# A change to a kernel

A Trainium2 kernel in Tile for eight cores. Each change is traced through the code before it is run; then its result is given, and at the end why.

## The inputs

From the reference program:

~~~python
kernel_name = 'mk_flamingo_gated_d1_seqx_r8_6c934b'
~~~

The reference program's inputs, by name, type and shape, before any split over the cores:

~~~text
x: bfloat16 [16, 128, 256]
ctx_2048: bfloat16 [16, 128, 256]
mask_Bx1x2048_fk1: bfloat16 [16, 1, 256]
g_xattn: bfloat16 [1]
g_ffn: bfloat16 [1]
L0_xattn_Wq: bfloat16 [128, 128]
L0_xattn_bq: bfloat16 [128]
L0_xattn_Wk: bfloat16 [128, 128]
L0_xattn_bk: bfloat16 [128]
L0_xattn_Wv: bfloat16 [128, 128]
L0_xattn_bv: bfloat16 [128]
L0_ffn_W_gate: bfloat16 [16, 256]
L0_ffn_W_qkv: bfloat16 [768, 256]
~~~

## The kernel

This version passes the check below.

~~~python
import math
from concourse import mybir
from concourse.masks import make_identity
F32 = mybir.dt.float32
BF16 = mybir.dt.bfloat16
U32 = mybir.dt.uint32
ALU = mybir.AluOpType
ACTF = mybir.ActivationFunctionType
AX = mybir.AxisListType
ENG = mybir.EngineType
CORES = ("core_a", "core_b", "hbm")
def input_shard_spec():
    return {
        "x": (CORES, None, None),
        "ctx_2048": (CORES, None, None),
        "mask_Bx1x2048_fk1": (CORES, None, None),
    }
def kernel(tc, ins, outs):
    nc = tc.nc
    out = outs[0]
    x, ctx, msk = ins["x"], ins["ctx_2048"], ins["mask_Bx1x2048_fk1"]
    with (
        tc.sbuf_pool(name="const", bufs=1) as cp,
        tc.sbuf_pool(name="work", bufs=2) as wp,
        tc.sbuf_pool(name="probs", bufs=4) as pp,
        tc.psum_pool(name="ps_s", bufs=2) as ps_s,
        tc.psum_pool(name="ps_o", bufs=2) as ps_o,
        tc.psum_pool(name="ps_m", bufs=2) as ps_m,
    ):
        sched = tc.manual_schedule(engines={ENG.PE, ENG.Activation, ENG.DVE, ENG.Pool, ENG.SP})
        sched.__enter__()
        x_sb = cp.tile([128, 2, 256], BF16, name="x_sb")
        c_sb = cp.tile([128, 2, 256], BF16, name="c_sb")
        w3 = cp.tile([128, 3, 128], BF16, name="w3")
        wqkv = cp.tile([128, 6, 256], BF16, name="wqkv")
        wg = cp.tile([16, 256], BF16, name="wg")
        bvrow = cp.tile([1, 128], BF16, name="bvrow")
        cbf = cp.tile([128, 8], BF16, name="cbf")
        ident = cp.tile([128, 128], BF16, name="ident")
        def col(ap):
            return ap.rearrange("(p a) -> p a", a=1)
        with nc.allow_non_contiguous_dma(reason="columns"):
            nc.sync.dma_start(out=x_sb[:, 0, :], in_=x[0])
            nc.scalar.dma_start(out=w3[:, 1, :], in_=ins["L0_xattn_Wk"][:, :])
            nc.scalar.dma_start(out=c_sb[:, 0, :], in_=ctx[0])
            nc.sync.dma_start(out=w3[:, 0, :], in_=ins["L0_xattn_Wq"][:, :])
            nc.sync.dma_start(out=cbf[:, 0:1], in_=col(ins["L0_xattn_bk"][:]))
            nc.sync.dma_start(out=cbf[:, 1:2], in_=col(ins["L0_xattn_bq"][:]))
            nc.scalar.preload_act_table_set("natural_log_exp_and_others")
            nc.sync.dma_start(out=w3[:, 2, :], in_=ins["L0_xattn_Wv"][:, :])
            nc.sync.dma_start(out=cbf[:, 2:6], in_=msk[:, :, :].rearrange("b a (s p) -> p (b a s)", p=128))
            nc.sync.dma_start(out=bvrow[0:1], in_=ins["L0_xattn_bv"][:].rearrange("(a f) -> a f", a=1))
            nc.sync.dma_start(out=c_sb[:, 1, :], in_=ctx[1])
            nc.sync.dma_start(out=x_sb[:, 1, :], in_=x[1])
            nc.sync.dma_start(out=cbf[:, 6:7], in_=col(ins["g_xattn"][:]).to_broadcast([128, 1]))
            nc.sync.dma_start(out=cbf[:, 7:8], in_=col(ins["g_ffn"][:]).to_broadcast([128, 1]))
            nc.sync.dma_start(out=wqkv[:], in_=ins["L0_ffn_W_qkv"][:, :].rearrange("(i p) c -> p i c", p=128))
            nc.sync.dma_start(out=wg[:], in_=ins["L0_ffn_W_gate"][:, :])
        make_identity(nc, ident[:])
        ones = cp.tile([1, 128], BF16, name="ones")
        nc.vector.memset(ones[:], 1.0)
        eps = cp.tile([128, 1], F32, name="eps")
        nc.vector.memset(eps[:], 1e-5)
        half = cp.tile([128, 1], F32, name="half")
        nc.vector.memset(half[:], -0.5)
        mcol = cp.tile([128, 1], BF16, name="mcol")
        nc.vector.memset(mcol[:], 1.0 / 256)
        def band(name, width, n):
            groups = 128 // (width * n)
            sel = cp.tile([128, n, groups], F32, name=name + "_s")
            nc.gpsimd.memset(sel[:], 1.0)
            for base, cm in ((0, 1), (width - 1, -1)):
                nc.gpsimd.affine_select(
                    out=sel[:], in_=sel[:], compare_op=ALU.is_ge, fill=0.0, base=base,
                    pattern=[[-width * cm, n], [-width * n * cm, groups]], channel_multiplier=cm,
                )
            m = cp.tile([128, n], F32, name=name)
            nc.vector.tensor_reduce(out=m[:], in_=sel[:], axis=AX.X, op=ALU.add)
            return m
        jmask = band("jmask", 8, 4)
        vmask = band("vmask", 16, 2)
        neg = cp.tile([128, 128], BF16, name="neg")
        nc.gpsimd.memset(neg[:], 0.0)
        nc.gpsimd.affine_select(
            out=neg[:], in_=neg[:], compare_op=ALU.is_ge, fill=-1.0e30, base=0,
            pattern=[[1, 128]], channel_multiplier=-1,
        )
        iota16 = cp.tile([128, 16], F32, name="iota16")
        nc.gpsimd.iota(iota16[:], pattern=[[1, 16]], base=0, channel_multiplier=0,
                       allow_small_or_imprecise_dtypes=True)
        vsh = [cp.tile([128, 17], BF16, name=f"vsh{b}") for b in range(2)]
        for b in range(2):
            nc.gpsimd.memset(vsh[b][:], 1.0)
        xn = cp.tile([128, 2, 256], BF16, name="xn")
        q_sb = cp.tile([128, 2, 256], BF16, name="q_sb")
        km = cp.tile([128, 4, 2, 256], BF16, name="km")
        vT = cp.tile([128, 2, 2, 16, 9], BF16, name="vT")
        w3T = cp.tile([128, 3, 128], BF16, name="w3T")
        cols = cp.tile([128, 8], F32, name="cols")
        kbias = cp.tile([128, 4], F32, name="kbias")
        gt = cp.tile([128, 2], F32, name="gt")
        tmg = cp.tile([128, 4], F32, name="tmg")
        xt_in = cp.tile([128, 2, 2, 128], BF16, name="xt_in")
        def bn(b):
            st = cp.tile([128, 6], F32, name=f"st{b}")
            mv = cp.tile([128, 2], F32, name=f"mv{b}")
            nc.vector.bn_stats(out=st[:], in_=x_sb[:, b, :])
            nc.vector.bn_aggr(out=mv[:], in_=st[:])
            return mv
        def normed(b, mv, rs):
            nc.vector.tensor_scalar(out=xn[:, b, :], in0=x_sb[:, b, :], scalar1=mv[:, 0:1], scalar2=rs[:],
                                    op0=ALU.subtract, op1=ALU.mult)
        mv0 = bn(0)
        ln0 = cp.tile([128, 1], F32, name="ln0")
        rs0 = cp.tile([128, 1], F32, name="rs0")
        nc.scalar.activation(out=ln0[:], in_=mv0[:, 1:2], func=ACTF.Ln, bias=eps[:])
        nc.scalar.activation(out=rs0[:], in_=ln0[:], func=ACTF.Exp, scale=-0.5)
        pw = ps_m.tile([128, 3, 128], BF16, tag="m", name="pw")
        nc.tensor.transpose(pw[:, 1, :], w3[:, 1, :], ident[:])
        nc.vector.tensor_copy(w3T[:, 1, :], pw[:, 1, :])
        nc.tensor.transpose(pw[:, 0, :], w3[:, 0, :], ident[:])
        nc.vector.tensor_copy(w3T[:, 0, :], pw[:, 0, :])
        pk0 = ps_o.tile([128, 256], F32, tag="o", name="pk0")
        nc.tensor.matmul(pk0[:], lhsT=w3T[:, 1, :], rhs=c_sb[:, 0, :], start=True, stop=True)
        normed(0, mv0, rs0)
        nc.vector.tensor_copy(cols[:, 0:2], cbf[:, 0:2])
        nc.vector.tensor_scalar(out=kbias[:], in0=jmask[:], scalar1=cols[:, 0:1], scalar2=None, op0=ALU.mult)
        pq0 = ps_o.tile([128, 256], F32, tag="o", name="pq0")
        nc.tensor.matmul(pq0[:], lhsT=w3T[:, 0, :], rhs=xn[:, 0, :], start=True, stop=True)
        nc.vector.tensor_scalar(out=km[:, 0, 0, :], in0=pk0[:], scalar1=cols[:, 0:1], scalar2=jmask[:, 0:1],
                                op0=ALU.add, op1=ALU.mult)
        nc.vector.tensor_scalar(out=q_sb[:, 0, :], in0=pq0[:], scalar1=cols[:, 1:2], scalar2=None, op0=ALU.add)
        for j in range(1, 4):
            nc.scalar.activation(out=km[:, j, 0, :], in_=pk0[:], func=ACTF.Identity, bias=kbias[:, j : j + 1],
                                 scale=jmask[:, j : j + 1])
        def v_weights():
            nc.tensor.transpose(pw[:, 2, :], w3[:, 2, :], ident[:])
            nc.vector.tensor_copy(w3T[:, 2, :], pw[:, 2, :])
            nc.vector.tensor_copy(cols[:, 2:8], cbf[:, 2:8])
        def v_project(b):
            pv = ps_m.tile([128, 2, 128], F32, tag="m", name="pv")
            for s in range(2):
                nc.tensor.matmul(pv[:, s, :], lhsT=c_sb[:, b, 128 * s : 128 * s + 128], rhs=w3T[:, 2, :],
                                 start=True, stop=False)
                nc.tensor.matmul(pv[:, s, :], lhsT=ones[0:1, 0:128], rhs=bvrow[0:1, :], start=False, stop=True)
            for s in range(2):
                mc = cols[:, 2 + 2 * b + s : 3 + 2 * b + s]
                nc.vector.tensor_scalar(out=vT[:, b, s, :, 0:8], in0=pv[:, s, :].rearrange("p (h d) -> p h d", d=8),
                                        scalar1=mc, scalar2=None, op0=ALU.mult)
                nc.gpsimd.tensor_copy(vT[:, b, s, :, 8], mc.to_broadcast([128, 16]))
        def gates():
            nc.scalar.activation(out=gt[:], in_=cols[:, 6:8], func=ACTF.Exp, scale=2.0)
            nc.vector.tensor_scalar(out=gt[:], in0=gt[:], scalar1=1.0, scalar2=None, op0=ALU.add)
            nc.vector.reciprocal(gt[:], gt[:])
            nc.vector.tensor_scalar(out=gt[:], in0=gt[:], scalar1=-2.0, scalar2=1.0, op0=ALU.mult, op1=ALU.add)
            nc.vector.tensor_scalar(out=tmg[:], in0=cols[:, 2:6], scalar1=gt[:, 0:1], scalar2=None, op0=ALU.mult)
        rs1 = cp.tile([128, 1], F32, name="rs1")
        def norm1():
            mv1 = bn(1)
            ve = cp.tile([128, 1], F32, name="ve")
            nc.vector.tensor_scalar(out=ve[:], in0=mv1[:, 1:2], scalar1=1e-5, scalar2=None, op0=ALU.add)
            nc.gpsimd.tensor_tensor(out=rs1[:], in0=ve[:], in1=half[:], op=ALU.pow)
            return mv1
        def qk1(mv1):
            normed(1, mv1, rs1)
            pk = ps_m.tile([128, 256], F32, tag="m", name="pk1")
            nc.tensor.matmul(pk[:], lhsT=w3T[:, 1, :], rhs=c_sb[:, 1, :], start=True, stop=True)
            pq = ps_m.tile([128, 256], F32, tag="m", name="pq1")
            nc.tensor.matmul(pq[:], lhsT=w3T[:, 0, :], rhs=xn[:, 1, :], start=True, stop=True)
            for j in range(4):
                nc.vector.tensor_scalar(out=km[:, j, 1, :], in0=pk[:], scalar1=cols[:, 0:1], scalar2=jmask[:, j : j + 1],
                                        op0=ALU.add, op1=ALU.mult)
            nc.vector.tensor_scalar(out=q_sb[:, 1, :], in0=pq[:], scalar1=cols[:, 1:2], scalar2=None, op0=ALU.add)
        def x_transposes():
            pt = ps_m.tile([128, 2, 2, 128], BF16, tag="m", name="ptx")
            for b in range(2):
                for ct in range(2):
                    nc.tensor.transpose(pt[:, b, ct, :], x_sb[:, b, 128 * ct : 128 * ct + 128], ident[:])
            nc.vector.tensor_copy(xt_in[:], pt[:])
        wT = cp.tile([128, 2, 785], BF16, name="wT")
        ws = cp.tile([128, 6], F32, name="ws")
        wgs = cp.tile([16, 1], F32, name="wgs")
        wc = cp.tile([128, 6, 256], BF16, name="wc")
        wgc = cp.tile([16, 256], BF16, name="wgc")
        def fw_sums(a):
            nc.vector.tensor_reduce(out=ws[:, 2 * a : 2 * a + 2], in_=wqkv[:, 2 * a : 2 * a + 2, :], axis=AX.X, op=ALU.add)
            nc.vector.tensor_scalar(out=ws[:, 2 * a : 2 * a + 2], in0=ws[:, 2 * a : 2 * a + 2], scalar1=-1.0 / 256,
                                    scalar2=None, op0=ALU.mult)
            if a == 0:
                nc.vector.tensor_reduce(out=wgs[:], in_=wg[:], axis=AX.X, op=ALU.add)
                nc.vector.tensor_scalar(out=wgs[:], in0=wgs[:], scalar1=-1.0 / 256, scalar2=None, op0=ALU.mult)
                nc.gpsimd.tensor_scalar(out=wgc[:], in0=wg[:], scalar1=wgs[:], scalar2=None, op0=ALU.add)
                nc.vector.memset(wT[:, :, 784:785], 1.0 / 256)
            for i in (2 * a, 2 * a + 1):
                nc.gpsimd.tensor_scalar(out=wc[:, i, :], in0=wqkv[:, i, :], scalar1=ws[:, i : i + 1], scalar2=None,
                                        op0=ALU.add)
        def fw_transposes(ct):
            pt = ps_m.tile([128, 1024], BF16, tag="m", name="pt")
            for i in range(6):
                nc.tensor.transpose(pt[:, 128 * i : 128 * i + 128], wc[:, i, 128 * ct : 128 * ct + 128], ident[:])
            nc.tensor.transpose(pt[:, 768:784], wgc[:, 128 * ct : 128 * ct + 128], ident[0:16, 0:16])
            nc.vector.tensor_copy(wT[:, ct, 0:256].rearrange("p (f g e) -> p f g e", f=2, g=4),
                                  pt[:, 0:256].rearrange("p (g f e) -> p f g e", f=2, g=4))
            nc.vector.tensor_copy(wT[:, ct, 256:768].rearrange("p (a d h) -> p a d h", a=2, d=16),
                                  pt[:, 256:768].rearrange("p (a h d) -> p a d h", a=2, d=16))
            nc.vector.tensor_copy(wT[:, ct, 768:784], pt[:, 768:784])
        every = [cp.tile([128, 8, 256], BF16, name=f"every{b}") for b in range(2)]
        mine = [cp.tile([128, 256], BF16, name=f"mine{b}") for b in range(2)]
        class Box:
            pass
        units = []
        for b in range(2):
            for pr in range(2):
                for j in range(4):
                    u = Box()
                    u.b, u.pr, u.j = b, pr, j
                    units.append(u)
        po = {}
        at = [cp.tile([128, 2, 16, 8], BF16, name=f"at{b}") for b in range(2)]
        xT = [cp.tile([128, 2, 128], BF16, name=f"xT{b}") for b in range(2)]
        def scores(u):
            u.sc = ps_s.tile([128, 2, 512], F32, tag="s", name="sc")
            for s in range(2):
                for gi in range(2):
                    g = 2 * u.pr + gi
                    nc.tensor.matmul(
                        u.sc[:, gi, 256 * s : 256 * s + 256],
                        lhsT=km[32 * g : 32 * g + 32, u.j, u.b, 128 * s : 128 * s + 128],
                        rhs=q_sb[32 * g : 32 * g + 32, u.b, :], start=True, stop=True,
                    )
        def expo(u):
            u.p = pp.tile([128, 2, 2, 256], BF16, tag="p", name="p")
            nc.scalar.activation(out=u.p[:].rearrange("p g s t -> p (g s t)"),
                                 in_=u.sc[:].rearrange("p g f -> p (g f)"),
                                 func=ACTF.Exp, scale=1.0 / math.sqrt(8.0))
        def values(u):
            if u.j == 0:
                po[u.b, u.pr] = ps_o.tile([128, 2, 8, 9], F32, tag="o", name="po")
            o = po[u.b, u.pr]
            for gi in range(2):
                hl = 4 * gi + u.j
                for tt in range(2):
                    for s in range(2):
                        nc.tensor.matmul(
                            o[:, tt, hl, :], lhsT=u.p[:, gi, s, 128 * tt : 128 * tt + 128],
                            rhs=vT[:, u.b, s, 8 * u.pr + hl, :], start=(s == 0), stop=(s == 1),
                        )
            if u.j == 3:
                rc = wp.tile([128, 2, 8], F32, tag="rc", name="rc")
                hs = slice(8 * u.pr, 8 * u.pr + 8)
                nc.vector.reciprocal(rc[:], o[:, :, :, 8])
                nc.vector.tensor_tensor(out=rc[:], in0=rc[:],
                                        in1=tmg[:, 2 * u.b : 2 * u.b + 2].unsqueeze(2).to_broadcast([128, 2, 8]), op=ALU.mult)
                nc.vector.tensor_tensor(out=at[u.b][:, :, hs, :], in0=o[:, :, :, 0:8],
                                        in1=rc[:].unsqueeze(3).to_broadcast([128, 2, 8, 8]), op=ALU.mult)
                cs = slice(64 * u.pr, 64 * u.pr + 64)
                nc.vector.tensor_tensor(out=xT[u.b][:, :, cs], in0=at[u.b][:, :, hs, :].rearrange("p t h d -> p t (h d)"),
                                        in1=xt_in[:, u.b, :, cs], op=ALU.add)
        ff = [Box(), Box()]
        def f_gate(b):
            f = ff[b]
            sq = cp.tile([128, 2, 128], BF16, name=f"sq{b}")
            if b == 1:
                nc.scalar.activation(out=sq[:], in_=xT[b][:], func=ACTF.Square)
            else:
                nc.gpsimd.tensor_tensor(out=sq[:], in0=xT[b][:], in1=xT[b][:], op=ALU.mult)
            f.pg = ps_m.tile([128, 18], F32, tag="m", name="pg")
            for ct in range(2):
                nc.tensor.matmul(f.pg[:, 0:17], lhsT=xT[b][:, ct, :], rhs=wT[:, ct, 768:785], start=(ct == 0), stop=(ct == 1))
            f.pkv = ps_o.tile([128, 2, 16, 16], F32, tag="o", name="pkv")
            def kv(a):
                for ct in range(2):
                    nc.tensor.matmul(f.pkv[:, a].rearrange("p d h -> p (d h)"), lhsT=xT[b][:, ct, :],
                                     rhs=wT[:, ct, 256 + 256 * a : 512 + 256 * a], start=(ct == 0), stop=(ct == 1))
            kv(0)
            for ct in range(2):
                nc.tensor.matmul(f.pg[:, 17:18], lhsT=sq[:, ct, :], rhs=mcol[:], start=(ct == 0), stop=(ct == 1))
            f.pq = ps_m.tile([128, 256], F32, tag="m", name="pqn")
            for ct in range(2):
                nc.tensor.matmul(f.pq[:], lhsT=xT[b][:, ct, :], rhs=wT[:, ct, 0:256], start=(ct == 0), stop=(ct == 1))
            kv(1)
        def f_pick(b):
            f = ff[b]
            m8 = cp.tile([128, 8], F32, name=f"m8{b}")
            nc.vector.max(out=m8[:], in_=f.pg[:, 0:16])
            i8 = cp.tile([128, 8], U32, name=f"i8{b}")
            nc.vector.max_index(out=i8[:], in_max=m8[:], in_values=f.pg[:, 0:16])
            f.ind = cp.tile([128, 16], BF16, name=f"ind{b}")
            nc.vector.tensor_scalar(out=f.ind[:], in0=iota16[:], scalar1=i8[:, 0:1], scalar2=None, op0=ALU.is_equal)
            st = cp.tile([128, 2], F32, name=f"s2{b}")
            nc.vector.tensor_copy(st[:], f.pg[:, 16:18])
            nv = cp.tile([128, 1], F32, name=f"nv{b}")
            nc.vector.scalar_tensor_tensor(out=nv[:], in0=st[:, 0:1], scalar=st[:, 0:1], in1=st[:, 1:2],
                                           op0=ALU.mult, op1=ALU.subtract)
            ln = cp.tile([128, 1], F32, name=f"lnf{b}")
            f.rs = cp.tile([128, 1], F32, name=f"rsf{b}")
            nc.scalar.activation(out=ln[:], in_=nv[:], func=ACTF.Ln, bias=eps[:], scale=-1.0)
            nc.scalar.activation(out=f.rs[:], in_=ln[:], func=ACTF.Exp, scale=-0.5)
            qn = cp.tile([128, 256], BF16, name=f"qn{b}")
            f.qn = qn
            if b == 1:
                nc.scalar.copy(qn[:], f.pq[:])
            indb = f.ind[:].unsqueeze(1).to_broadcast([128, 16, 16])
            f.indb = indb
            ksel = cp.tile([128, 16, 16], BF16, name=f"ksel{b}")
            ks = cp.tile([128, 16], BF16, name=f"ks{b}")
            nc.vector.tensor_tensor(out=ksel[:], in0=f.pkv[:, 0], in1=indb, op=ALU.mult)
            with nc.allow_low_precision(reason="one nonzero term"):
                nc.vector.tensor_reduce(out=ks[:], in_=ksel[:], axis=AX.X, op=ALU.add)
            ksr = cp.tile([128, 8, 16], BF16, name=f"ksr{b}")
            nc.vector.tensor_copy(ksr[:], ks[:].unsqueeze(1).to_broadcast([128, 8, 16]))
            f.ksr = ksr
            f.dr = cp.tile([128, 128], BF16, name=f"dr{b}")
            nc.vector.tensor_scalar(out=f.dr[:], in0=ident[:], scalar1=f.rs[:], scalar2=None, op0=ALU.mult)
            if b == 0:
                nc.vector.tensor_copy(qn[:], f.pq[:])
            f.m8 = m8
        def f_heads(b):
            f = ff[b]
            pks = ps_m.tile([128, 128], BF16, tag="m", name="pks")
            nc.tensor.transpose(pks[:], f.ksr[:].rearrange("p r d -> p (r d)"), ident[:])
            f.ksT = cp.tile([128, 128], BF16, name=f"ksT{b}")
            nc.vector.tensor_copy(f.ksT[:], pks[:])
            pqT = ps_m.tile([128, 2, 128], F32, tag="m", name="pqT")
            for hf in range(2):
                nc.tensor.matmul(pqT[:, hf, :], lhsT=f.qn[:, 128 * hf : 128 * hf + 128], rhs=f.dr[:], start=True, stop=True)
            f.qT = cp.tile([128, 2, 2, 128], BF16, name=f"qT{b}")
            for v in range(2):
                if b == 1 and v == 1:
                    nc.scalar.activation(out=f.qT[:, v], in_=pqT[:], func=ACTF.Copy, scale=vmask[:, v : v + 1])
                else:
                    nc.vector.tensor_scalar(out=f.qT[:, v], in0=pqT[:], scalar1=vmask[:, v : v + 1], scalar2=None,
                                            op0=ALU.mult)
            f.rs4 = cp.tile([128, 1], F32, name=f"rs4{b}")
            nc.vector.tensor_scalar(out=f.rs4[:], in0=f.rs[:], scalar1=0.25, scalar2=None, op0=ALU.mult)
            f.ng = cp.tile([128, 1], F32, name=f"ng{b}")
            nc.vector.tensor_scalar(out=f.ng[:], in0=f.m8[:, 0:1], scalar1=-1.0, scalar2=f.rs[:], op0=ALU.mult, op1=ALU.mult)
        def f_share(b):
            f = ff[b]
            eg = cp.tile([128, 16], F32, name=f"eg{b}")
            se = cp.tile([128, 1], F32, name=f"se{b}")
            nc.scalar.activation(out=eg[:], in_=f.lg[:], func=ACTF.Exp, bias=f.ng[:], scale=f.rs[:], accum_out=se[:])
            vsel = cp.tile([128, 16, 16], F32, name=f"vsel{b}")
            vs = cp.tile([128, 16], F32, name=f"vs{b}")
            nc.vector.tensor_tensor(out=vsel[:], in0=f.pkv[:, 1], in1=f.indb, op=ALU.mult)
            nc.vector.tensor_reduce(out=vs[:], in_=vsel[:], axis=AX.X, op=ALU.add)
            t1 = cp.tile([128, 1], F32, name=f"t1{b}")
            nc.vector.reciprocal(t1[:], se[:])
            nc.vector.tensor_scalar(out=t1[:], in0=t1[:], scalar1=f.rs[:], scalar2=gt[:, 1:2], op0=ALU.mult, op1=ALU.mult)
            nc.vector.tensor_scalar(out=vsh[b][:, 0:16], in0=vs[:], scalar1=t1[:], scalar2=None, op0=ALU.mult)
        def f_save(b):
            f = ff[b]
            f.lg = cp.tile([128, 16], F32, name=f"lgs{b}")
            nc.vector.tensor_copy(f.lg[:], f.pg[:, 0:16])
        def f_residual(b):
            f = ff[b]
            px = ps_m.tile([128, 256], F32, tag="m", name="px")
            for tt in range(2):
                nc.tensor.matmul(px[:, 128 * tt : 128 * tt + 128], lhsT=at[b][:, tt].rearrange("p h d -> p (h d)"),
                                 rhs=ident[:], start=True, stop=True)
            f.x1 = cp.tile([128, 256], F32, name=f"x1{b}")
            nc.vector.tensor_tensor(out=f.x1[:], in0=px[:], in1=x_sb[:, b, :], op=ALU.add)
        def f_scores(b, u):
            f = ff[b]
            f.sc = ps_s.tile([128, 2, 512], F32, tag="s", name="sf")
            for gi in range(2):
                nc.tensor.matmul(f.sc[:, gi, :], lhsT=ident[:],
                                 rhs=neg[:].unsqueeze(1).to_broadcast([128, 4, 128]), start=True, stop=True)
            for v in range(2):
                for gi in range(2):
                    g = 2 * u + gi
                    nc.tensor.matmul(f.sc[:, gi, 256 * v : 256 * v + 256],
                                     lhsT=f.ksT[32 * g : 32 * g + 32, :],
                                     rhs=f.qT[32 * g : 32 * g + 32, v].rearrange("p a q -> p (a q)"),
                                     start=False, stop=True, skip_group_check=True)
            return f.sc
        def f_exp(b, sc):
            f = ff[b]
            p = pp.tile([128, 2, 2, 2, 128], BF16, tag="p", name="pf")
            nc.scalar.activation(out=p[:].rearrange("p g v a q -> p (g v a q)"),
                                 in_=sc[:].rearrange("p g f -> p (g f)"), func=ACTF.Exp, scale=f.rs4[:])
            return p
        def f_values(b, u, p):
            f = ff[b]
            py = ps_o.tile([128, 8, 17], F32, tag="o", name="py")
            for gi in range(2):
                for hf in range(2):
                    for v in range(2):
                        hl = 4 * gi + 2 * hf + v
                        nc.tensor.matmul(py[:, hl, :], lhsT=p[:, gi, v, hf, :], rhs=vsh[b][:], start=True, stop=True)
            ry = wp.tile([128, 8], F32, tag="ry", name="ry")
            nc.vector.reciprocal(ry[:], py[:, :, 16])
            y = wp.tile([128, 8, 16], F32, tag="y", name="y")
            nc.vector.tensor_tensor(out=y[:], in0=py[:, :, 0:16], in1=ry[:].unsqueeze(2).to_broadcast([128, 8, 16]),
                                    op=ALU.mult)
            cs = slice(128 * u, 128 * u + 128)
            nc.vector.tensor_tensor(out=mine[b][:, cs], in0=f.x1[:, cs], in1=y[:].rearrange("p h d -> p (h d)"), op=ALU.add)
        def gather(b):
            with tc.collective(replica_groups=[list(range(8))], shared_outs=[every[b][:]], sems=1) as cc:
                (recv,) = cc.sems
                inc = cc.remote_dma_broadcast_einops(every[b][:], mine[b][:], remote_sem=recv, repeat="R p f -> S p R f")
                cc.wait_inc(recv, inc, acquire=[every[b][:]])
            nc.sync.dma_start(out=out[:, :, :].rearrange("(r k) p f -> k p r f", k=2)[b], in_=every[b][:])
        box = Box()
        def do_norm1():
            box.mv1 = norm1()
        after = {
            0: [v_weights, lambda: v_project(0)],
            1: [gates, do_norm1],
            2: [lambda: v_project(1), lambda: qk1(box.mv1)],
            3: [x_transposes, lambda: fw_sums(0)],
            4: [lambda: fw_sums(1)],
            5: [lambda: fw_sums(2)],
            7: [lambda: fw_transposes(0)],
            8: [lambda: fw_transposes(1)],
            9: [lambda: f_gate(0)],
            10: [lambda: f_save(0), lambda: f_pick(0)],
            11: [lambda: f_heads(0)],
            12: [lambda: f_share(0), lambda: f_residual(0)],
        }
        n = len(units)
        scores(units[0])
        for i in range(n):
            if i + 1 < n:
                scores(units[i + 1])
            expo(units[i])
            if i > 0:
                values(units[i - 1])
            for fn in after.get(i, ()):
                fn()
        s00 = f_scores(0, 0)
        p00 = f_exp(0, s00)
        values(units[n - 1])
        f_gate(1)
        s01 = f_scores(0, 1)
        f_save(1)
        f_pick(1)
        f_heads(1)
        p01 = f_exp(0, s01)
        f_values(0, 0, p00)
        s10 = f_scores(1, 0)
        p10 = f_exp(1, s10)
        s11 = f_scores(1, 1)
        f_share(1)
        f_values(0, 1, p01)
        p11 = f_exp(1, s11)
        f_residual(1)
        f_values(1, 0, p10)
        f_values(1, 1, p11)
        sched.__exit__(None, None, None)
        gather(0)
        gather(1)
~~~

## The check

Each version is built for the chip and then run in the instruction-level simulator with its race detector on. The run must end, and the outputs must be finite and agree with the reference within bounds. A version can fail by a data race, a semaphore race, a deadlock, NaN or inf, wrong values, a read of memory that it has not written, or a refusal by the build. The simulator fills memory that was never written with NaN and refuses most reads of bytes that still belong to an earlier tile. Tile gives a tile its slot at its first write; tiles of one tag take their slots in the order in which the code first writes them, while other ready work may be reordered; a deadlock over slots is found when the kernel is built.

## Change 1, to the kernel above

~~~diff
--- before.py
+++ after.py
@@ -161,15 +161,18 @@
             nc.vector.tensor_scalar(out=ve[:], in0=mv1[:, 1:2], scalar1=1e-5, scalar2=None, op0=ALU.add)
             nc.gpsimd.tensor_tensor(out=rs1[:], in0=ve[:], in1=half[:], op=ALU.pow)
             return mv1
-        def qk1(mv1):
-            normed(1, mv1, rs1)
+        k1 = cp.tile([128, 256], BF16, name="k1")
+        def keys1():
             pk = ps_m.tile([128, 256], F32, tag="m", name="pk1")
             nc.tensor.matmul(pk[:], lhsT=w3T[:, 1, :], rhs=c_sb[:, 1, :], start=True, stop=True)
+            nc.vector.tensor_scalar(out=k1[:], in0=pk[:], scalar1=cols[:, 0:1], scalar2=None, op0=ALU.add)
+            for j in range(4):
+                nc.gpsimd.tensor_scalar(out=km[:, j, 1, :], in0=k1[:], scalar1=jmask[:, j : j + 1], scalar2=None,
+                                        op0=ALU.mult)
+        def queries1(mv1):
+            normed(1, mv1, rs1)
             pq = ps_m.tile([128, 256], F32, tag="m", name="pq1")
             nc.tensor.matmul(pq[:], lhsT=w3T[:, 0, :], rhs=xn[:, 1, :], start=True, stop=True)
-            for j in range(4):
-                nc.vector.tensor_scalar(out=km[:, j, 1, :], in0=pk[:], scalar1=cols[:, 0:1], scalar2=jmask[:, j : j + 1],
-                                        op0=ALU.add, op1=ALU.mult)
             nc.vector.tensor_scalar(out=q_sb[:, 1, :], in0=pq[:], scalar1=cols[:, 1:2], scalar2=None, op0=ALU.add)
         def x_transposes():
             pt = ps_m.tile([128, 2, 2, 128], BF16, tag="m", name="ptx")
@@ -183,17 +186,17 @@
         wc = cp.tile([128, 6, 256], BF16, name="wc")
         wgc = cp.tile([16, 256], BF16, name="wgc")
         def fw_sums(a):
-            nc.vector.tensor_reduce(out=ws[:, 2 * a : 2 * a + 2], in_=wqkv[:, 2 * a : 2 * a + 2, :], axis=AX.X, op=ALU.add)
-            nc.vector.tensor_scalar(out=ws[:, 2 * a : 2 * a + 2], in0=ws[:, 2 * a : 2 * a + 2], scalar1=-1.0 / 256,
-                                    scalar2=None, op0=ALU.mult)
+            sl = slice(2 * a, 2 * a + 2)
+            nc.vector.tensor_reduce(out=ws[:, sl], in_=wqkv[:, sl, :], axis=AX.X, op=ALU.add)
+            nc.vector.tensor_scalar(out=ws[:, sl], in0=ws[:, sl], scalar1=-1.0 / 256, scalar2=None, op0=ALU.mult)
             if a == 0:
                 nc.vector.tensor_reduce(out=wgs[:], in_=wg[:], axis=AX.X, op=ALU.add)
                 nc.vector.tensor_scalar(out=wgs[:], in0=wgs[:], scalar1=-1.0 / 256, scalar2=None, op0=ALU.mult)
-                nc.gpsimd.tensor_scalar(out=wgc[:], in0=wg[:], scalar1=wgs[:], scalar2=None, op0=ALU.add)
+        def fw_centre(i):
+            nc.vector.tensor_scalar(out=wc[:, i, :], in0=wqkv[:, i, :], scalar1=ws[:, i : i + 1], scalar2=None, op0=ALU.add)
+            if i == 0:
+                nc.vector.tensor_scalar(out=wgc[:], in0=wg[:], scalar1=wgs[:], scalar2=None, op0=ALU.add)
                 nc.vector.memset(wT[:, :, 784:785], 1.0 / 256)
-            for i in (2 * a, 2 * a + 1):
-                nc.gpsimd.tensor_scalar(out=wc[:, i, :], in0=wqkv[:, i, :], scalar1=ws[:, i : i + 1], scalar2=None,
-                                        op0=ALU.add)
         def fw_transposes(ct):
             pt = ps_m.tile([128, 1024], BF16, tag="m", name="pt")
             for i in range(6):
@@ -405,18 +408,20 @@
         def do_norm1():
             box.mv1 = norm1()
         after = {
-            0: [v_weights, lambda: v_project(0)],
-            1: [gates, do_norm1],
-            2: [lambda: v_project(1), lambda: qk1(box.mv1)],
-            3: [x_transposes, lambda: fw_sums(0)],
-            4: [lambda: fw_sums(1)],
-            5: [lambda: fw_sums(2)],
-            7: [lambda: fw_transposes(0)],
-            8: [lambda: fw_transposes(1)],
-            9: [lambda: f_gate(0)],
-            10: [lambda: f_save(0), lambda: f_pick(0)],
-            11: [lambda: f_heads(0)],
-            12: [lambda: f_share(0), lambda: f_residual(0)],
+            0: [v_weights, lambda: v_project(0), do_norm1],
+            1: [keys1],
+            2: [gates, lambda: queries1(box.mv1)],
+            3: [lambda: v_project(1), lambda: fw_sums(0)],
+            4: [x_transposes, lambda: fw_sums(1)],
+            5: [lambda: fw_sums(2), lambda: fw_centre(0)],
+            6: [lambda: fw_centre(1), lambda: fw_centre(2), lambda: fw_centre(3)],
+            7: [lambda: fw_centre(4), lambda: fw_centre(5)],
+            8: [lambda: fw_transposes(0)],
+            9: [lambda: fw_transposes(1)],
+            11: [lambda: f_gate(0)],
+            12: [lambda: f_save(0), lambda: f_pick(0)],
+            13: [lambda: f_heads(0)],
+            14: [lambda: f_share(0), lambda: f_residual(0)],
         }
         n = len(units)
         scores(units[0])
~~~

### Trace

1. Hunks in the diff's order.
   - Hunk 1 splits `qk1` into `keys1` and `queries1`. It adds `k1` (bf16, 512 bytes per partition, pool `cp`) and moves four maskings into `km[:, j, 1, :]` from Vector to GpSimd. It touches tiles `pk1` and `pq1` of tag `m`.
   - Hunk 2 splits `fw_sums`. The centring of `wc` and `wgc` and the memset of `wT[:, :, 784:785]` move into `fw_centre(i)`, and `wc` and `wgc` go from GpSimd to Vector.
   - Hunk 3 rewrites the table `after`. It moves `do_norm1`, `keys1`, `gates`, `v_project(1)`, `x_transposes`, the centring, `fw_transposes` and the four `f_*` steps to other iterations.

2. Hunk 1, operands. Is each new operand legal? `nc.vector.tensor_scalar(out=k1[:], in0=pk[:], scalar1=cols[:, 0:1], ...)` has one PSUM tensor input and an SBUF output, both on Vector. The GpSimd instructions read `k1` and `jmask` and write `km`, all in SBUF. The Trainium skill's PSUM page says GpSimd cannot touch PSUM, and here it reads the copy `k1`, not `pk`. The values match too: `jmask` is 0 or 1, so rounding to bf16 before the mask gives the same number as rounding after it.

3. Hunk 1, writers. `cols[:, 0:2]` is written before the loop, `w3T[:, 1, :]` by the preamble copy, `c_sb[:, 1, :]` by a DMA. `k1` is written once, before its four reads. `queries1` calls `normed(1, mv1, rs1)`; `rs1` and `box.mv1` come from `do_norm1`, now at iteration 0, and `queries1` is at iteration 2. All are written first.

4. Who reads `km[:, j, 1]` and `q_sb[:, 1]`? Units are numbered 8*b + 4*pr + j, so b = 1 starts at unit 8. `scores(units[8])` is issued at i = 7, while the writers stand at i = 1 and i = 2. Closed by `scores(units[i + 1])`.

5. Hunk 2. `fw_centre(0)` stands at i = 5, following `fw_sums(2)` there; `ws[:, 0:2]` came at i = 3, `ws[:, 2:4]` at i = 4 and `ws[:, 4:6]` at i = 5. The last centring, `fw_centre(5)`, is at i = 7, and `fw_transposes(0)` at i = 8 reads all six `wc` and `wgc`. `wgs` is written at i = 3 under `a == 0` and read at i = 5. Column 784 of `wT` is set at i = 5 and first read by `f_gate(0)` at i = 11. Every input has an earlier writer.

6. Hunk 3, run by hand. One trip does `scores(units[i + 1])`, `expo(units[i])`, `values(units[i - 1])`, then the functions of `after[i]`.
   - i = 0: `scores` 1, `expo` 0, then `v_weights`, `v_project(0)`, `do_norm1`.
   - i = 1: `values(units[0])` reads `vT[:, 0]`, written at i = 0; then `keys1`.
   - i = 2: `values(units[1])`, then `gates`, which reads `cols[:, 2:8]` from `v_weights`.
   - i = 3: `values(units[2])`, then `v_project(1)` and `fw_sums(0)`.
   - i = 4: `values(units[3])`, then `x_transposes` and `fw_sums(1)`.

7. Does `values(units[3])` have all its inputs? Unit 3 is b = 0, pr = 0, j = 3, so the branch `if u.j == 3:` runs. It reads `tmg[:, 0:2]`, written by `gates` at i = 2, which is in time. It then issues the add into `xT[u.b][:, :, cs]` with `in1=xt_in[:, u.b, :, cs]`, that is `xt_in[:, 0, :, 0:64]`.

8. Who writes `xt_in`? Its only writer is `nc.vector.tensor_copy(xt_in[:], pt[:])` inside `x_transposes`. The new table has `4: [x_transposes, ...]`, and `for fn in after.get(i, ()):` follows `values(units[i - 1])` within the trip. So the add of i = 4 stands ahead of the copy of i = 4 in the code. The old table had it under 3, one trip earlier.

9. Could dependency tracking put the copy first? It records reads and writes in the order in which the code issues them. At the add there is no earlier write of `xt_in`, so there is no write for the read to wait on; the later copy becomes a write that must come after the read. Both are also on Vector, whose queue is strict FIFO in the skill's engine table. The add therefore reads bytes that nothing has written. The tile has not even had its first write, so it has no slot by then. Nothing else initialises it: no memset or DMA names `xt_in`.

10. The second such read, `values(units[7])` at i = 8, and those at b = 1 follow the copy. Only the first quarter of the heads for b = 0 is affected, on every schedule; the resulting `xT[0]` feeds `f_gate(0)`.

11. Remaining places: tag `o`, two slots. The order is `pk0`, `pq0`, po(0,0), po(0,1), po(1,0) first written at i = 9, `pkv` at i = 11, po(1,1) at i = 13. `pkv` takes the slot of po(0,1), last read at i = 8. po(1,1) takes that of po(1,0), last read by `values(units[11])` at i = 12, ahead of it. `pkv` ends at `f_share(0)` at i = 14, before the next `pkv` after the loop. No cycle.

12. Tag `m`, two slots: `pw`, `pv`, `pk1`, `pq1`, `pv`, `ptx`, two `pt`, then `pg` and `pqn` at i = 11. Those two are last read in `f_pick(0)` at i = 12, and nothing of tag `m` is opened between; `pks` and `pqT` follow at i = 13. `f_scores(0, 0)` after the loop uses `f.ksT`, `f.qT` and `f.rs4` from i = 13, and `vsh[0]` from i = 14. These close.

13. Weighing. The one fault is certain: the add at i = 4 reads `xt_in` before its only write. The form it takes could be a complaint at build about a tile with no slot, or NaN met downstream, but the first event is the read of unwritten memory. The forecast is a failure by that read.

Verdict before the run: it reads memory that it has not written, or goes out of bounds (chance of passing: 3 in 100).

### Result

The version read memory that it had not written, or went out of bounds.

~~~text
concourse.bass_interp.WorkerFailure: Worker process crashed during simulation: 1 (exit code 1), 2 (exit code 1), 3 (exit code 1), 4 (exit code 1), 5 (exit code 1), 6 (exit code 1), 7 (exit code 1), 8 (exit code 1)
Worker 1 raised RuntimeError: Attempt to read data for sbuf tensor xt_in_182 (id: 35) accessed memory that's uninitialized
(The other workers' errors are in this exception's `raised`, and on stderr.)
~~~

## Trying a fix

Steps 8 and 9 found this fault: the message's `xt_in_182` is tile `xt_in`, and the uninitialized read is the add from `values(units[3])` at i = 4. Entry `4: [x_transposes, ...]` set it off on workers 1 to 8. The repair returns `x_transposes` to entry 3.

~~~diff
--- before.py
+++ after.py
@@ -412,6 +412,6 @@
             1: [keys1],
             2: [gates, lambda: queries1(box.mv1)],
-            3: [lambda: v_project(1), lambda: fw_sums(0)],
-            4: [x_transposes, lambda: fw_sums(1)],
+            3: [x_transposes, lambda: v_project(1), lambda: fw_sums(0)],
+            4: [lambda: fw_sums(1)],
             5: [lambda: fw_sums(2), lambda: fw_centre(0)],
             6: [lambda: fw_centre(1), lambda: fw_centre(2), lambda: fw_centre(3)],
~~~

The copy into `xt_in` now precedes `values(units[3])`, so its add has data. Tag `m` becomes `pw`, `pv`, `pk1`, `pq1`, `ptx`, `pv`, then two `pt`; each takes a slot whose last reader was issued earlier. `ptx` needs only `x_sb` and `ident`. Space is unchanged by the patch. The remaining risk is a second fault hidden in the moved `f_*` steps or the GpSimd maskings, but their inputs and slots recount cleanly, so a pass is likely. Chance of passing: 93 in 100.

The patched version passed the check.

The pass confirms that the build accepts the new order and that the reads of `xt_in` find data; the patched version was not run on a chip. The patch cures the fault and gives up only the later place of `x_transposes`; it could also stand after `v_project(1)` in entry 3. The printed read error is worker 1's; the other seven show only exit code 1, and all eight run the same code.

## Why change 1 failed

The rule is that a read waits only for writes issued ahead of it in the code; a writer issued later is ordered after the read. It comes from the dependency tracking of step 9, and the Trainium skill's TensorE page gives the Vector queue as strict FIFO, so the queue keeps that order too. Before the change, `x_transposes` in entry 3 put the copy one trip ahead of the add. A chip would be harmed too: the add would take stale SBUF bytes into `xT[0]` and on into `f_gate(0)` (not run).

The trace in hindsight. The forecast was right. Steps 8 and 9 decided it, with the right cause. Step 10 is false where it says "Only the first quarter of the heads for b = 0 is affected": for `u.pr` = 0 the slice `hs` covers 8 of the 16 heads and `cs` 64 of the 128 columns, so half of them are affected. Step 1 is loose where it speaks of "the four `f_*` steps": six functions stand in four entries. Step 12 is false where it says that `f_scores(0, 0)` uses `f.rs4` and `vsh[0]`: it reads only `f.ksT`, `f.qT`, `ident` and `neg`, while `f_exp` reads `f.rs4` and `f_values` reads `vsh[0]`. Its list of tag `m` also stops at `pks` and `pqT` and leaves out `px` of `f_residual(0)` at i = 14, also tag `m`; the patched version shows that neither slip does harm. Step 13 left open a complaint at build; the result settles that the build succeeded and the simulator refused the read. No second fault was named, and the patched version showed none.

To carry over. When work is moved between entries of a schedule table, check for each moved writer that it is issued before the first reader, including readers that the loop body itself issues ahead of the table's functions in the same trip.
